# A change to a kernel

A Trainium2 kernel in raw Bass. Each change is traced through the code before it is run; then its result is given, and at the end why.

## The inputs

From the reference program:

~~~python
kernel_name = 'mk_recurrent_d2_jaxref_r8_4e01af'
~~~

The reference program's inputs, by name, type and shape:

~~~text
L0_attn_x: float32 [4, 1024, 128]
L0_attn_W_in: float32 [512, 128]
L0_attn_conv_w: float32 [256, 1, 4]
L0_attn_conv_b: float32 [256]
L0_attn_W_x: float32 [32, 256]
L0_attn_W_dt: float32 [256, 256]
L0_attn_b_dt: float32 [256]
L0_attn_A_log: float32 [16]
L0_attn_D_param: float32 [256]
L0_attn_W_out: float32 [128, 256]
L0_attn_ln_g: float32 [256]
L0_attn_ln_b: float32 [256]
L0_ffn_wg: float32 [128, 8]
L0_ffn_W: float32 [8, 128, 128]
L0_ffn_b: float32 [8, 128]
L1_attn_Wq: float32 [128, 128]
L1_attn_bq: float32 [128]
L1_attn_Wk: float32 [128, 128]
L1_attn_bk: float32 [128]
L1_attn_Wv: float32 [128, 128]
L1_attn_bv: float32 [128]
L1_attn_Wo: float32 [128, 128]
L1_attn_bo: float32 [128]
L1_ffn_gate_w: float32 [128, 8]
L1_ffn_w1: float32 [8, 128, 512]
L1_ffn_w2: float32 [8, 512, 128]
~~~

## The kernel

This version passes the check below. Parts that the changes do not touch are left out, as marked.

~~~python
from contextlib import ExitStack
import numpy as np
import concourse.bass as bass
from concourse import mybir
F32 = mybir.dt.float32
BF16 = mybir.dt.bfloat16
I32 = mybir.dt.int32
ALU = mybir.AluOpType
ACT = mybir.ActivationFunctionType
AX_X = mybir.AxisListType.X
P = 128
B, T, D = 4, 1024, 128
NBLK = T // P
HALF = T // 2
DI, NH2 = 256, 2
NS = 16
TAPS = 4
E = 8
CAP0 = B * T // E
K1 = 2 * T // E
H, HD = 16, 8
HG = 4
HID = 512
EPS = 1e-5
PARTS = 96
ONE_BITS = 29
def mixed_layers(nc, t, out):
    with ExitStack() as ctx:
        def sb(name, shape, dt=F32, stack=ctx):
            return stack.enter_context(nc.sbuf_tensor(name, shape, dt))
        def sem(name):
            return ctx.enter_context(nc.semaphore(name))
        ps = ctx.enter_context(nc.psum_tensor("ps", [P, 8, HALF], F32))
        def banks(b, n, parts=P):
            return ps[0:parts, b:b + n, :].rearrange("p b c -> p (b c)")
        def over(ap, axis, n):
            v = ap.unsqueeze(axis)
            shape = list(v.shape)
            shape[axis] = n
            return v.broadcast_to(shape)
# ... lines 41 to 63 left out
        def sb0(name, shape, dt=F32):
            return sb(name, shape, dt, l0)
# ... lines 66 to 89 left out
        hs = [sb0(f"hs{i}", [P, NH2, T]) for i in range(2)]
        hc = [sb0(f"hc{i}", [P, NH2, T]) for i in range(2)]
        c_sb = [sb0(f"c_sb{i}", [P, T]) for i in range(2)]
# ... lines 93 to 95 left out
        first = sb0("first", [P, NBLK])
# ... lines 97 to 114 left out
        q_op = sb("q_op", [PARTS, H, T], BF16)
        k_op = sb("k_op", [PARTS, H, T], BF16)
        big = [sb(f"big{i}", [P, HG, T]) for i in range(2)]
        v_tok = sb("v_tok", [P, NBLK, P])
        v_grp = sb("v_grp", [P, NBLK, HG, 32])
        top = sb("top", [P, H * NBLK])
        top_parts = sb("top_parts", [P, 3, P], BF16)
        top_rest = sb("top_rest", [P, P])
        o_T = sb("o_T", [P, T])
# ... lines 124 to 141 left out
        flat = [t_[:].rearrange("p h t -> p (h t)") for t_ in big]
# ... lines 143 to 145 left out
        acc = attT
        hid = [flat[0][:, j * T:(j + 1) * T] for j in range(4)]
        gate_sb = [flat[1][:, j * T:(j + 1) * T] for j in range(2)]
        grest = flat[1][0:PARTS, 2 * T:3 * T]
        gmid = flat[1][0:PARTS, 3 * T:3 * T + T // 2].bitcast(BF16)
        weighted = flat[1][:, 3 * T + HALF:4 * T]
        parts_dram = nc.dram_tensor("parts_dram", (2, 3, P, T), BF16, kind="Internal").ap()
        top_dram = nc.dram_tensor("top_dram", (3, H * NBLK, P), BF16, kind="Internal").ap()
        sems = {}
        def S(name):
            if name not in sems:
                sems[name] = sem(name)
            return sems[name]
# ... lines 159 to 166 left out
        N_LOADS = 16 * len(loads)
# ... lines 168 to 173 left out
        HID_AHEAD = 8
        EXP_AHEAD = 5
        TILE = (0, 1, 2, 0, 1, 2, 0, 1)
        LAG = (2, 2, 5, 3, 3, 3, 3, 3)
        conv_b, b_dt, ln_g, ln_b, d_par = (chan[:, i, :] for i in range(5))
        def alone(engine):
            engine.sem_inc(S("passed"), 1)
        block = ctx.enter_context(nc.Block())
        @block.sync
        def _(sp):
# ... lines 184 to 190 left out
            def store_parts(b, i):
                sp.wait_ge(S("qk_parts_ready"), 2 * b + i + 1)
                sp.dma_start(parts_dram[i].rearrange("j p t -> p j t"), qk_parts[i]).then_inc(S("parts_stored"), 16)
            with sp.Fori(0, B) as b:
# ... lines 195 to 199 left out
                for i in range(3):
                    for j in range(3):
                        r = (3 * i + j) * HD
                        sp.dma_start(q_op[r:r + HD], parts_dram[0, i].rearrange("(h d) t -> d h t", d=HD)).then_inc(S("ops_loaded"), 16)
                        sp.dma_start(k_op[r:r + HD], parts_dram[1, j].rearrange("(h d) t -> d h t", d=HD)).then_inc(S("ops_loaded"), 16)
                sp.wait_ge(S("top_parts_ready"), b + 1)
                sp.dma_start(top_dram.rearrange("j r q -> r j q"), top_parts[:]).then_inc(S("top_stored"), 16)
                sp.wait_ge(S("top_stored"), 16 * b + 16)
                sp.dma_start(q_op[72:75], top_dram.rearrange("j (h k) q -> j h (k q)", h=H)).then_inc(S("top_loaded"), 16)
                with sp.Fori(0, E // 2) as e2:
                    for i in range(2):
# ... lines 211 to 218 left out
        def _(pool):
# ... lines 220 to 222 left out
            i.then_inc(S("taps_ready"), 1)
            pool.sem_inc(S("hc_ready"), 2)
            def times_c(i, n):
                pool.wait_ge(S("scanned"), n + 3)
                pool.wait_ge(S("c_ready"), n + 2)
                pool.wait_ge(S("summed"), n + 1)
                nc.gpsimd.tensor_tensor(hc[i][:], hs[i][:], over(c_sb[i][:], 1, NH2),
                                        ALU.mult).then_inc(S("hc_ready"), 1)
            with pool.Fori(0, B) as b:
                pool.wait_ge(S("u1_ready"), b + 1)
                nc.gpsimd.tensor_tensor(hc[0][:], hs[1][:], dA[0][:], ALU.subtract).then_inc(S("lost_ready"), 1)
                with pool.Fori(0, NS // 2) as s2:
                    for i in range(2):
                        times_c(i, b * NS + s2 * 2 + i)
        @block.scalar
        def _(act):
            A = nc.scalar.activation
            act.wait_ge(S("w_loaded"), N_LOADS)
            A(a_exp[:], a_log[:], ACT.Exp).then_inc(S("a_exp_ready"), 1)
            act.sem_inc(S("c_ready"), 1)
            act.wait_ge(S("setup"), 1)
            def decay(i, s, n):
                act.wait_ge(S("scanned"), n + 1)
                act.wait_ge(S("dt_seen"), 1)
                A(dA[i][:, :, 1:], dt_[:, :, 1:], ACT.Exp, scale=a_neg[:, bass.ds(s, 1)]).then_inc(S("decay_ready"), 1)
            def keep_c(i, n):
                act.wait_ge(S("c_ps"), n + 1)
                act.wait_ge(S("hc_ready"), n + 1)
                A(c_sb[i][:], banks(2, 2), ACT.Copy).then_inc(S("c_ready"), 1)
            with act.Fori(0, B) as b:
                act.wait_ge(S("var_ready"), 2 * b + 1)
                A(std[:], mv[:, :, 1], ACT.Sqrt, bias=eps_col[:]).then_inc(S("std_ready"), 1)
                act.wait_ge(S("xnT_ps"), 2 * b + 1)
                A(xnT[:, TAPS - 1:], banks(0, 2), ACT.Copy).then_inc(S("xnT_ready"), 1)
                act.wait_ge(S("z_ps"), b + 1)
                A(zs[:].rearrange("p h t -> p (h t)"), banks(2, 4), ACT.Silu).then_inc(S("zs_ready"), 1)
# ... lines 259 to 291 left out
                act.wait_ge(S("yc_ready"), b + 1)
                A(dA[0][:], hs[1][:], ACT.Square).then_inc(S("sq_ready"), 1)
                act.wait_ge(S("yvar_ps"), b + 1)
                A(c_sb[0][:], banks(2, 2), ACT.Ln, bias=eps_col[:]).then_inc(S("lnvar"), 1)
                act.wait_ge(S("lnvar"), b + 1)
                A(c_sb[1][:], c_sb[0][:], ACT.Exp, scale=-0.5).then_inc(S("yrstd_ready"), 1)
                act.wait_ge(S("yn_ready"), b + 1)
                for h in range(NH2):
# ... lines 300 to 303 left out
                act.wait_ge(S("xnT_ps"), 2 * b + 2)
                A(xnT[:, TAPS - 1:], banks(0, 2), ACT.Copy).then_inc(S("xnT_ready"), 1)
                act.wait_ge(S("lg_ready"), 2 * b + 2)
                A(ex[:], lg[:], ACT.Exp).then_inc(S("ex_ready"), 1)
            act.sem_inc(S("hid_ready"), 2)
            act.sem_inc(S("gate_sb_ready"), 1)
            act.wait_ge(S("w1_loaded"), N_LOADS1)
            with act.Fori(0, B) as b:
                for i in range(2):
                    act.wait_ge(S("rot_ready"), 2 * b + i + 1)
                    A(qk_parts[i][:, 0, :], rot[i][0], ACT.Copy).then_inc(S("qk_part1"), 1)
                for i in range(2):
                    act.wait_ge(S("qk_rest"), 2 * b + i + 1)
                    A(qk_parts[i][:, 1, :], rot[i][1], ACT.Copy).then_inc(S("qk_part2"), 1)
                act.wait_ge(S("top_ps"), b + 1)
                A(top_parts[:, 0, :], ps[:, 0, 0:P], ACT.Copy).then_inc(S("top_part1"), 1)
                act.wait_ge(S("top_rest_ready"), b + 1)
                A(top_parts[:, 1, :], top_rest[:], ACT.Copy).then_inc(S("top_part2"), 1)
                with act.Fori(0, H // HG) as g:
                    with act.Fori(0, NBLK // 2) as k2:
                        for i in range(2):
                            m = b * 32 + g * 8 + k2 * 2 + i
                            act.wait_ge(S("pv_done"), m + 1)
                            for j in range(HG):
                                pos_ = i * HG + j
                                act.wait_ge(S("sT_ps"), m * HG + j + 1)
                                A(big[i][:, j, :], banks(2 * TILE[pos_], 2), ACT.Exp, scale=HD ** -0.5).then_inc(S("exp_done"), 1)
                    act.wait_ge(S("pv_done"), b * 32 + g * 8 + 8 + 2)
                    A(o_T[:], banks(6, 2), ACT.Copy).then_inc(S("o_ready"), 1)
                act.wait_ge(S("attT_ps"), b + 1)
                A(attT[:], banks(0, 2), ACT.Copy).then_inc(S("attT_ready"), 1)
                act.wait_ge(S("s1_ps"), b + 1)
                A(s1T[:], banks(2, 2), ACT.Identity, bias=b_qk[:, 4:5]).then_inc(S("s1_ready"), 1)
                act.wait_ge(S("gpadT_ps"), b + 1)
                A(gparts1[:], banks(0, 2, PARTS), ACT.Copy).then_inc(S("gpart1"), 1)
                act.wait_ge(S("grest_ready"), b + 1)
                A(gparts1[32:64, :], grest[32:64, :], ACT.Copy)
                A(gmid[64:96, :], grest[64:96, :], ACT.Copy).then_inc(S("gpart2"), 1)
                with act.Fori(0, E // 2) as e2:
                    for i in range(2):
                        n = b * E + e2 * 2 + i
                        act.wait_ge(S("gate1_ps"), n + 1)
                        act.wait_ge(S("acc_done"), 2 * n + 2)
                        A(gate_sb[i], banks(0, 2), ACT.Copy).then_inc(S("gate_sb_ready"), 1)
                        for u in range(4):
                            act.wait_ge(S("hid_ps"), 4 * n + u + 1)
                            act.wait_ge(S("hid_used"), 4 * n + u - 3 + HID_AHEAD)
                            A(hid[u], banks(2 + 2 * (u % 2), 2), ACT.Gelu_apprx_tanh).then_inc(S("hid_ready"), 1)
                act.wait_ge(S("acc_done"), 2 * E * b + 2 * E + 4)
                A(acc_bf[:], acc[:], ACT.Copy).then_inc(S("acc_bf_ready"), 1)
                act.wait_ge(S("acc_bf_ready"), b + 1)
                A(silu_bf[:], acc_bf[:], ACT.Silu).then_inc(S("silu_ready"), 1)
        @block.vector
        def _(dve):
            V = nc.vector
# ... lines 359 to 363 left out
            V.memset(gate0[:], 0.0)
            V.memset(taken[:], 0.0)
            dve.wait_ge(S("a_exp_ready"), 1)
            V.tensor_scalar(a_neg[:], a_exp[:], -1.0, None, ALU.mult).then_inc(S("setup"), 1)
            dve.sem_inc(S("scanned"), 2)
            dve.sem_inc(S("b_used"), 1)
            dve.sem_inc(S("parts_ready"), 1)
            dve.sem_inc(S("dt_seen"), 1)
            dve.wait_ge(S("x_loaded"), 16 * B)
            dve.wait_ge(S("w_loaded"), N_LOADS)
            def norm(b, n):
                for k in range(NBLK):
                    i = V.bn_stats(bn[:, k, :], x_all[:, b, k, :])
# ... lines 377 to 389 left out
            def router(b, n, bank, result):
                logits = ps[:, bank, 0:NBLK * E].rearrange("p (k e) -> p k e", e=E)
                dve.wait_ge(S("lg_ps"), n + 1)
                V.tensor_reduce(m8[:], logits, AX_X, ALU.max).then_inc(S("m8_ready"), 1)
                dve.wait_ge(S("m8_ready"), n + 1)
                V.tensor_tensor(lg[:], logits, over(m8[:], 2, E), ALU.subtract).then_inc(S("lg_ready"), 1)
                dve.wait_ge(S("ex_ready"), n + 1)
                V.tensor_reduce(s8[:], ex[:], AX_X, ALU.add).then_inc(S("s8_ready"), 1)
                dve.wait_ge(S("s8_ready"), n + 1)
                V.reciprocal(r8[:], s8[:]).then_inc(S("r8_ready"), 1)
                dve.wait_ge(S("r8_ready"), n + 1)
                V.tensor_tensor(result, ex[:], over(r8[:], 2, E), ALU.mult).then_inc(S("probs_ready"), 1)
                dve.wait_ge(S("probs_ready"), n + 1)
            def remainders(parts, n):
                dve.wait_ge(S("part1"), n + 1)
                dve.wait_ge(S("parts_ready"), n + 1)
                V.tensor_tensor(rest[:], banks(0, 2, PARTS), parts[:], ALU.subtract).then_inc(S("rest_ready"), 1)
                dve.wait_ge(S("rest_ready"), n + 1)
                dve.wait_ge(S("part2"), n + 1)
                V.tensor_tensor(parts[64:96, :], rest[64:96, :], mid[64:96, :], ALU.subtract).then_inc(S("parts_ready"), 1)
            def scan_step(i, n):
                dve.wait_ge(S("b_ps"), n + 1)
                dve.wait_ge(S("hc_ready"), n + 1)
                V.tensor_tensor(hs[i][:], dtx[:], over(banks(0, 2), 1, NH2), ALU.mult).then_inc(S("b_used"), 1)
                dve.wait_ge(S("b_used"), n + 2)
                dve.wait_ge(S("decay_ready"), n + 1)
                h = hs[i][:].rearrange("p h t -> p (h t)")
                V.tensor_tensor_scan(h, dA[i][:].rearrange("p h t -> p (h t)"), h, 0.0,
                                     ALU.mult, ALU.add).then_inc(S("scanned"), 1)
            with dve.Fori(0, B) as b:
                norm(b, 2 * b)
                router(b, 2 * b, 0, probs0[:])
                V.tensor_reduce(pmax[:], probs0[:], AX_X, ALU.max).then_inc(S("pmax_ready"), 1)
                dve.wait_ge(S("pmax_ready"), b + 1)
                V.tensor_tensor(eqw[:], probs0[:], over(pmax[:], 2, E), ALU.is_equal).then_inc(S("eq_ready"), 1)
                dve.wait_ge(S("eq_ready"), b + 1)
                V.tensor_tensor(eqw[:], eqw[:], over(rank_w[:], 1, NBLK), ALU.mult).then_inc(S("eqw_ready"), 1)
                dve.wait_ge(S("eqw_ready"), b + 1)
                V.tensor_reduce(first[:], eqw[:], AX_X, ALU.max).then_inc(S("first_ready"), 1)
                dve.wait_ge(S("first_ready"), b + 1)
                V.tensor_tensor(choice_bf[:], eqw[:], over(first[:], 2, E), ALU.is_equal).then_inc(S("choice_ready"), 1)
                V.tensor_tensor(choice[:], eqw[:], over(first[:], 2, E), ALU.is_equal).then_inc(S("choice_f32_ready"), 1)
                dve.wait_ge(S("pos_ps"), b + 1)
                V.tensor_tensor(pos[:], ps[:, 6, 0:NBLK * E].rearrange("p (k e) -> p k e", e=E),
                                over(taken[:], 1, NBLK), ALU.add).then_inc(S("pos_ready"), 1)
                dve.wait_ge(S("pos_ready"), b + 1)
                dve.wait_ge(S("choice_f32_ready"), b + 1)
                V.scalar_tensor_tensor(kept[:], pos[:], float(CAP0), choice[:], ALU.is_lt, ALU.mult).then_inc(S("kept_ready"), 1)
                V.tensor_tensor(taken[:], taken[:], ps[:, 7, 0:E], ALU.add)
                dve.wait_ge(S("kept_ready"), b + 1)
# ... lines 440 to 447 left out
                dve.wait_ge(S("u_ready"), b + 1)
                V.tensor_scalar(hs[1][:], dA[0][:], 1.0, -1.0, ALU.add, ALU.add).then_inc(S("u1_ready"), 1)
                remainders(gparts, 2 * b + 1)
                dve.wait_ge(S("ln_ready"), b + 1)
                V.tensor_tensor(hs[0][:], hs[0][:], dA[1][:], ALU.add).then_inc(S("relu_ln_ready"), 1)
                dve.wait_ge(S("lost_ready"), b + 1)
                dve.wait_ge(S("relu_ln_ready"), b + 1)
                for i in range(2):
                    V.memset(dA[i][:, :, 0:1], 0.0)
                V.tensor_tensor(dt_[:], hs[0][:], hc[0][:], ALU.subtract).then_inc(S("dt_ready"), 1)
                dve.wait_ge(S("dt_ready"), b + 1)
                V.tensor_tensor(dtx[:], dt_[:], xc[:], ALU.mult).then_inc(S("dtx_ready"), 1)
                for e in range(E):
                    dve.wait_ge(S("gate_ps"), b * E + e + 1)
                    dve.wait_ge(S("ffn_done"), b * E + e + 1)
                    V.tensor_tensor(xg[e % 2][:], xnT[:, TAPS - 1:], banks(2 + 2 * (e % 2), 2), ALU.mult).then_inc(S("xg_ready"), 1)
                with dve.Fori(0, NS // 2) as s2:
                    for i in range(2):
                        scan_step(i, b * NS + s2 * 2 + i)
                dve.wait_ge(S("ymean_ps"), b + 1)
                V.tensor_tensor(hs[1][:], hs[0][:], over(banks(0, 2), 1, NH2), ALU.subtract).then_inc(S("yc_ready"), 1)
                dve.wait_ge(S("yc_ready"), b + 1)
                dve.wait_ge(S("yrstd_ready"), b + 1)
                V.tensor_tensor(hc[0][:], hs[1][:], over(c_sb[1][:], 1, NH2), ALU.mult).then_inc(S("yn_ready"), 1)
                dve.wait_ge(S("yg_ready"), b + 1)
                for h in range(NH2):
                    i = V.scalar_tensor_tensor(hc[0][:, h, :], xc[:, h, :], d_par[:, h:h + 1], hc[1][:, h, :], ALU.mult, ALU.add)
                i.then_inc(S("yd_ready"), 1)
                dve.wait_ge(S("yd_ready"), b + 1)
                V.tensor_tensor(hc[1][:], hc[0][:], zs[:], ALU.mult).then_inc(S("mix_ready"), 1)
                dve.wait_ge(S("s0_ps"), b + 1)
                V.tensor_tensor(c_sb[0][:], s_gT[:], banks(0, 2), ALU.mult).then_inc(S("sg_ready"), 1)
                dve.wait_ge(S("sgT_ps"), b + 1)
                V.tensor_tensor(x_all[:, b].rearrange("p k d -> p (k d)"), x_all[:, b].rearrange("p k d -> p (k d)"),
# ... lines 482 to 490 left out
            V.memset(bit[:], 1 << ONE_BITS)
            V.memset(gpad[:], 0.0)
            V.memset(v_grp[:], 0.0).then_inc(S("setup1"), 1)
            dve.wait_ge(S("setup1"), 1)
            V.memset(v_grp[:, :, :, HD:HD + 1], 1.0).then_inc(S("setup1"), 1)
            dve.sem_inc(S("top_done"), 4)
            dve.sem_inc(S("acc_done"), 4)
            dve.sem_inc(S("thr_step"), 1)
            def by_block(ap):
                return over(ap, 2, NBLK)
            with dve.Fori(0, ONE_BITS + 1) as i:
                dve.wait_ge(S("thr_step"), i + 1)
                V.tensor_tensor(cand[:], thr[:], bit[:], ALU.bitwise_or).then_inc(S("cand_ready"), 1)
# ... lines 504 to 506 left out
                V.scalar_tensor_tensor(step[:], ps[:, 0, 0:B * E].rearrange("p (b e) -> p b e", e=E), float(K1), bit[:],
                                       ALU.is_ge, ALU.mult).then_inc(S("step_ready"), 1)
                dve.wait_ge(S("step_ready"), i + 1)
                V.tensor_scalar(bit[:], bit[:], 1, None, ALU.logical_shift_right)
# ... lines 511 to 515 left out
            V.tensor_scalar(need[:], ps[:, 0, 0:B * E].rearrange("p (b e) -> p b e", e=E), -1.0, float(K1),
                            ALU.mult, ALU.add).then_inc(S("need_ready"), 1)
            dve.wait_ge(S("need_ready"), 1)
            V.tensor_tensor(picked[:], ps[:, 1, 0:B * NBLK * E].rearrange("p (b k e) -> p b k e", b=B, e=E),
                            by_block(need[:]), ALU.is_lt).then_inc(S("need_ready"), 1)
            dve.wait_ge(S("need_ready"), 2)
            V.tensor_tensor(picked[:], picked[:], at_thr[:], ALU.mult).then_inc(S("need_ready"), 1)
            dve.wait_ge(S("need_ready"), 3)
            V.tensor_tensor(picked[:], picked[:], over_thr[:], ALU.add).then_inc(S("need_ready"), 1)
            dve.wait_ge(S("need_ready"), 4)
            V.tensor_tensor(gate1[:], picked[:], probs[:], ALU.mult).then_inc(S("need_ready"), 1)
            dve.wait_ge(S("need_ready"), 5)
            dve.wait_ge(S("w1_loaded"), N_LOADS1)
            with dve.Fori(0, B) as b:
                V.tensor_scalar(xT[:], xn1T_all[:, b, :], 1.0, None, ALU.mult).then_inc(S("xT_ready"), 1)
                for i in range(2):
                    dve.wait_ge(S("qk_ps"), 2 * b + i + 1)
                    V.scalar_tensor_tensor(rot[i][0], banks(4 * i, 2), b_qk[:, 2 * i:2 * i + 1], cos[:], ALU.add, ALU.mult)
                    V.scalar_tensor_tensor(rot[i][1], banks(4 * i + 2, 2), b_qk[:, 2 * i + 1:2 * i + 2], sin[:],
                                           ALU.add, ALU.mult).then_inc(S("halves_ready"), 1)
                    dve.wait_ge(S("halves_ready"), 2 * b + i + 1)
                    V.tensor_tensor(rot[i][0], rot[i][0], rot[i][1], ALU.add).then_inc(S("rot_ready"), 1)
# ... lines 538 to 544 left out
                    V.tensor_tensor(qk_parts[i][:, 2, :], rot[i][1], qk_parts[i][:, 1, :], ALU.subtract).then_inc(S("qk_parts_ready"), 1)
                dve.wait_ge(S("v_ps"), b + 1)
                V.tensor_tensor(v_tok[:], banks(0, 2).rearrange("p (k c) -> p k c", k=NBLK), over(b_v[:], 1, NBLK),
                                ALU.add).then_inc(S("v_ready"), 1)
                with dve.Fori(0, H) as h:
                    for k in range(NBLK):
                        dve.wait_ge(S("s_ps"), b * P + h * NBLK + k + 1)
                        V.tensor_reduce(top[:, bass.ds(h * NBLK + k, 1)], banks(2 * (k % 4), 2), AX_X, ALU.max).then_inc(S("top_done"), 1)
                dve.wait_ge(S("top_part1"), b + 1)
                V.tensor_tensor(top_rest[:], ps[:, 0, 0:P], top_parts[:, 0, :], ALU.subtract).then_inc(S("top_rest_ready"), 1)
                dve.wait_ge(S("top_rest_ready"), b + 1)
                dve.wait_ge(S("top_part2"), b + 1)
                V.tensor_tensor(top_parts[:, 2, :], top_rest[:], top_parts[:, 1, :], ALU.subtract).then_inc(S("top_parts_ready"), 1)
                dve.wait_ge(S("v_ready"), b + 1)
                alone(dve)
                with dve.Fori(0, H // HG) as g:
                    ng = b * 4 + g
                    dve.wait_ge(S("pv_done"), ng * 8 + 2)
                    V.tensor_scalar(v_grp[:, :, :, 0:HD],
                                    v_tok[:, :, bass.ds(g * HG * HD, HG * HD)].rearrange("p k (j d) -> p k j d", j=HG),
                                    1.0, None, ALU.mult).then_inc(S("v_grp_ready"), 1)
                    dve.wait_ge(S("o_ps"), ng + 1)
                    o = banks(0, 2).rearrange("p (k j c) -> p k j c", k=NBLK, j=HG)
                    V.reciprocal(rsum[:], o[:, :, :, HD]).then_inc(S("rsum_ready"), 1)
                    dve.wait_ge(S("rsum_ready"), ng + 1)
                    V.tensor_tensor(att[:, :, bass.ds(g * HG * HD, HG * HD)].rearrange("p k (j d) -> p k j d", j=HG),
                                    o[:, :, :, 0:HD], over(rsum[:], 3, HD), ALU.mult).then_inc(S("att_ready"), 1)
                for i in range(3):
                    j = V.tensor_scalar(gpad[:, :, 32 * i:32 * i + E], gate1[:, b], 1.0, None, ALU.mult)
                j.then_inc(S("gpad_ready"), 1)
                dve.wait_ge(S("gpart1"), b + 1)
                V.tensor_tensor(grest, banks(0, 2, PARTS), gparts1[:], ALU.subtract).then_inc(S("grest_ready"), 1)
                dve.wait_ge(S("grest_ready"), b + 1)
                dve.wait_ge(S("gpart2"), b + 1)
# ... lines 579 to 582 left out
                with dve.Fori(0, E // 2) as e2:
                    for i in range(2):
                        n = b * E + e2 * 2 + i
                        dve.wait_ge(S("gate_sb_ready"), n + 2)
                        for c in range(2):
                            cs = slice(c * HALF, (c + 1) * HALF)
                            dve.wait_ge(S("hid_used"), 4 * n + 2 * c + 2 + HID_AHEAD)
                            dve.wait_ge(S("acc_done"), 2 * n + c + 4)
                            V.tensor_tensor(weighted, ps[:, 6 + c, :], gate_sb[i][:, cs], ALU.mult).then_inc(S("weighted_ready"), 1)
                            dve.wait_ge(S("weighted_ready"), 2 * n + c + 1)
                            V.tensor_tensor(acc[:, cs], acc[:, cs], weighted, ALU.add).then_inc(S("acc_done"), 1)
                dve.wait_ge(S("silu_ready"), b + 1)
                dve.wait_ge(S("s1_ready"), b + 1)
                V.tensor_tensor(o_T[:], s1T[:], silu_bf[:], ALU.mult).then_inc(S("sg1_ready"), 1)
                dve.wait_ge(S("sg1_ps"), b + 1)
                xb = x_all[:, b].rearrange("p k d -> p (k d)")
                V.tensor_tensor(xb, xb, banks(0, 2), ALU.add).then_inc(S("out_ready"), 1)
        @block.tensor
        def _(pe):
            M = nc.tensor.matmul
# ... lines 603 to 605 left out
            pe.sem_inc(S("summed"), 2)
            pe.sem_inc(S("ffn_done"), 2)
            cols = [slice(c * HALF, (c + 1) * HALF) for c in range(2)]
            def turn(src, bank):
                for k in range(NBLK):
                    i = nc.tensor.transpose(ps[:, bank + k // 4, (k % 4) * P:(k % 4 + 1) * P], src(k), ident[:])
                return i
            def logits(wg, bank):
                for k in range(NBLK):
                    i = M(ps[:, bank, k * E:(k + 1) * E], xnT[:, TAPS - 1 + k * P:TAPS - 1 + (k + 1) * P], wg[:],
                          start=True, stop=True)
                i.then_inc(S("lg_ps"), 1)
            def spread(s, bank, done):
                for c in range(2):
                    i = M(ps[:, bank + c, :], pick[:, s, :], bc[:, cols[c]], start=True, stop=True)
                i.then_inc(S(done), 1)
            def steps_bc(s, n):
                pe.wait_ge(S("b_used"), n + 1)
                spread(s, 0, "b_ps")
                pe.wait_ge(S("c_ready"), n + 1)
                spread(s + NS, 2, "c_ps")
            def sum_states(i, n):
                pe.wait_ge(S("hc_ready"), n + 3)
                for h in range(NH2):
                    for c in range(2):
                        m = M(ps[:, 4 + 2 * h + c, :], ident[:], hc[i][:, h, cols[c]], start=False, stop=False,
                              skip_group_check=True)
                m.then_inc(S("summed"), 1)
            with pe.Fori(0, B) as b:
                pe.wait_ge(S("xn_ready"), 2 * b + 1)
                turn(lambda k: xn[:, k, :], 0).then_inc(S("xnT_ps"), 1)
                pe.wait_ge(S("xnT_ready"), 2 * b + 1)
                for h in range(NH2):
# ... lines 639 to 683 left out
                def gate_out(e):
                    if e >= 2:
                        pe.wait_ge(S("xg_ready"), b * E + e - 1)
                    for c in range(2):
                        i = M(ps[:, 2 + 2 * (e % 2) + c, :], pick[:, e, :], gparts[:, cols[c]], start=True, stop=True)
                    i.then_inc(S("gate_ps"), 1)
# ... lines 690 to 698 left out
                pe.wait_ge(S("s_g_ready"), b + 1)
                for k in range(4):
                    M(ps[:, 4 + k, :], zeros_bf[:, 0:P], zeros_bf[:], start=True, stop=False, skip_group_check=True)
                n0 = b * NS
                steps_bc(0, n0)
                steps_bc(1, n0 + 1)
                sum_states(0, n0)
                with pe.Fori(1, NS // 2) as s2:
                    for i in range(2):
                        steps_bc(s2 * 2 + i, n0 + s2 * 2 + i)
                        sum_states(1 - i, n0 + s2 * 2 + i - 1)
                sum_states(1, n0 + NS - 1)
                for src, bank, ready, done in ((hs[0], 0, "y_ready", "ymean_ps"), (dA[0], 2, "sq_ready", "yvar_ps")):
                    pe.wait_ge(S(ready), b + 1)
                    for c in range(2):
                        for k in range(NH2):
                            i = M(ps[:, bank + c, :], mean_w[:], src[:, k, cols[c]], start=(k == 0), stop=(k == NH2 - 1))
# ... lines 716 to 721 left out
                pe.wait_ge(S("sg_ready"), b + 1)
                turn(lambda k: c_sb[0][:, k * P:(k + 1) * P], 2).then_inc(S("sgT_ps"), 1)
                pe.wait_ge(S("xn_ready"), 2 * b + 2)
                turn(lambda k: xn[:, k, :], 0).then_inc(S("xnT_ps"), 1)
                pe.wait_ge(S("xnT_ready"), 2 * b + 2)
                pe.wait_ge(S("x1_ready"), b + 1)
                logits(wg1, 2)
            def count(what, bank):
                for k in range(NBLK):
                    i = M(ps[:, bank, 0:B * E].rearrange("p (b e) -> p b e", e=E), ones_bf[:], what[:, :, k, :],
                          start=(k == 0), stop=(k == NBLK - 1))
                return i
# ... lines 734 to 747 left out
            pe.sem_inc(S("pv_done"), 2)
            pe.sem_inc(S("exp_done"), EXP_AHEAD)
            pe.sem_inc(S("hid_used"), HID_AHEAD)
            with pe.Fori(0, B) as b:
# ... lines 752 to 765 left out
                with pe.Fori(0, H) as h:
                    for k in range(NBLK):
                        pe.wait_ge(S("top_done"), b * P + h * NBLK + k + 1)
                        for c in range(2):
                            m = M(ps[:, 2 * (k % 4) + c, :], q_op[:, h, k * P:(k + 1) * P], k_op[:, h, cols[c]],
                                  start=True, stop=True)
                        m.then_inc(S("s_ps"), 1)
                pe.wait_ge(S("top_done"), b * P + P + 4)
                nc.tensor.transpose(ps[:, 0, 0:P], top[:], ident[:]).then_inc(S("top_ps"), 1)
                pe.wait_ge(S("top_loaded"), 16 * b + 16)
                alone(pe)
                with pe.Fori(0, H // HG) as g:
                    ng = b * 4 + g
                    def scores(k, i):
                        for j in range(HG):
                            pos_ = i * HG + j
                            pe.wait_ge(S("exp_done"), (ng * 8 + k) * HG + j + 1 - LAG[pos_] + EXP_AHEAD)
                            for c in range(2):
                                m = M(ps[:, 2 * TILE[pos_] + c, :], k_op[:, g * HG + j, k * P:(k + 1) * P],
                                      q_op[:, g * HG + j, cols[c]], start=True, stop=True)
                            m.then_inc(S("sT_ps"), 1)
                    def sum_values(k, i):
                        pe.wait_ge(S("exp_done"), (ng * 8 + k) * HG + HG + EXP_AHEAD)
                        for c in range(2):
                            for j in range(HG):
                                m = M(ps[32 * j:32 * j + 32, 6 + c, :], v_grp[:, k, j, :], big[i][:, j, cols[c]],
                                      start=False, stop=False, skip_group_check=True)
                        m.then_inc(S("pv_done"), 1)
                    pe.wait_ge(S("v_grp_ready"), ng + 1)
                    for c in range(2):
                        M(ps[:, 6 + c, :], zeros_bf[:, 0:P], zeros_bf[:], start=True, stop=False, skip_group_check=True)
                    scores(0, 0)
                    for k in range(1, NBLK):
                        scores(k, k % 2)
                        sum_values(k - 1, (k - 1) % 2)
                    sum_values(NBLK - 1, 1)
                    pe.wait_ge(S("o_ready"), ng + 1)
                    turn(lambda k: o_T[:, k * P:(k + 1) * P], 0).then_inc(S("o_ps"), 1)
                    pe.wait_ge(S("att_ready"), ng + 1)
                turn(lambda k: att[:, k, :], 0).then_inc(S("attT_ps"), 1)
                pe.wait_ge(S("attT_ready"), b + 1)
                for c in range(2):
                    m = M(ps[:, 2 + c, :], w_o[:], attT[:, cols[c]], start=True, stop=True)
                m.then_inc(S("s1_ps"), 1)
                pe.wait_ge(S("gpad_ready"), b + 1)
# ... lines 811 to 818 left out
                    def hidden(i, u):
                        pe.wait_ge(S("hid_ready"), 4 * (n2 + i) + u + 1 - 2 + 2)
                        for q in range(2):
                            m = M(ps[:, 2 + 2 * (u % 2) + q, :], w1[i][:, (2 * (u % 2) + q) * P:(2 * (u % 2) + q + 1) * P],
                                  xT[:, cols[u // 2]], start=True, stop=True)
                        m.then_inc(S("hid_ps"), 1)
                    def down(i, u):
                        pe.wait_ge(S("hid_ready"), 4 * (n2 + i) + u + 1 + 2)
                        if u % 2 == 0:
                            pe.wait_ge(S("acc_done"), 2 * (n2 + i) + u // 2 + 3)
                        for q in range(2):
                            m = M(ps[:, 6 + u // 2, :], w2[i][:, 2 * (u % 2) + q, :], hid[u][:, cols[q]],
                                  start=(u % 2 == 0 and q == 0), stop=(u % 2 == 1 and q == 1))
                        m.then_inc(S("hid_used"), 1)
# ... lines 833 to 847 left out
def rotary_tables():
    inv = (np.float32(1.0) / np.float32(10000.0) ** (np.arange(0, HD, 2, dtype=np.float32) / np.float32(HD)))
    angle = np.arange(T, dtype=np.float32)[None, :] * inv[:, None].astype(np.float32)
    angle = np.tile(np.concatenate([angle, angle]), (H, 1)).astype(np.float32)
    sign = np.where(np.arange(P) % 2 == 0, -1.0, 1.0).astype(np.float32)[:, None]
    return {"cos": np.cos(angle), "sin": sign * np.sin(angle)}
def host_constants():
# ... lines 855 to 860 left out
    return {
# ... lines 862 to 867 left out
        "rank_w": np.tile(np.arange(E, 0, -1, dtype=np.float32), (P, 1)),
    }
def kernel(**inputs):
# ... lines 871 to 873 left out
    def halves(w):
        return w.reshape(2, P, -1).transpose(1, 0, 2)
# ... lines 876 to 904 left out
    aps = {k[3:]: nc.dram_tensor(k, v.shape, mybir.dt.from_np(v.dtype), kind="ExternalInput").ap()
           for k, v in arrays.items()}
    out = nc.dram_tensor("out", (B, T, D), F32, kind="ExternalOutput").ap()
# ... lines 908 to 911 left out
~~~

## The check

Each version is built for the chip and then run in the instruction-level simulator with its race detector on. The run must end, and the outputs must be finite and agree with the reference within bounds. A version can fail by a data race, a semaphore race, a deadlock, NaN or inf, wrong values, a read of memory that it has not written, or a refusal by the build. The simulator fills memory that was never written with NaN and refuses most reads of bytes that still belong to an earlier tile.

## Change 1, to the kernel above

~~~diff
--- before.py
+++ after.py
@@ -23,6 +23,7 @@
 HID = 512
 EPS = 1e-5
 PARTS = 96
+LOWEST = float(np.finfo(np.float32).min)
 ONE_BITS = 29
 def mixed_layers(nc, t, out):
     with ExitStack() as ctx:
@@ -149,6 +150,8 @@
         grest = flat[1][0:PARTS, 2 * T:3 * T]
         gmid = flat[1][0:PARTS, 3 * T:3 * T + T // 2].bitcast(BF16)
         weighted = flat[1][:, 3 * T + HALF:4 * T]
+        top_run = [flat[i][:, 0:T].rearrange("p (k t) -> p k t", k=2) for i in range(2)]
+        half_sb = [flat[i][:, 7 * HALF:8 * HALF] for i in range(2)]
         parts_dram = nc.dram_tensor("parts_dram", (2, 3, P, T), BF16, kind="Internal").ap()
         top_dram = nc.dram_tensor("top_dram", (3, H * NBLK, P), BF16, kind="Internal").ap()
         sems = {}
@@ -226,8 +229,7 @@
                 pool.wait_ge(S("scanned"), n + 3)
                 pool.wait_ge(S("c_ready"), n + 2)
                 pool.wait_ge(S("summed"), n + 1)
-                nc.gpsimd.tensor_tensor(hc[i][:], hs[i][:], over(c_sb[i][:], 1, NH2),
-                                        ALU.mult).then_inc(S("hc_ready"), 1)
+                nc.gpsimd.tensor_tensor(hc[i][:, 1], hs[i][:, 1], c_sb[i][:], ALU.mult).then_inc(S("hc_ready"), 1)
             with pool.Fori(0, B) as b:
                 pool.wait_ge(S("u1_ready"), b + 1)
                 nc.gpsimd.tensor_tensor(hc[0][:], hs[1][:], dA[0][:], ALU.subtract).then_inc(S("lost_ready"), 1)
@@ -315,21 +317,37 @@
                 for i in range(2):
                     act.wait_ge(S("qk_rest"), 2 * b + i + 1)
                     A(qk_parts[i][:, 1, :], rot[i][1], ACT.Copy).then_inc(S("qk_part2"), 1)
+                with act.Fori(0, H) as h:
+                    for k in range(NBLK):
+                        n = b * P + h * NBLK + k
+                        act.wait_ge(S("s_ps"), n + 1)
+                        act.wait_ge(S("top_done"), n + 3)
+                        A(half_sb[k % 2], ps[:, 2 * (k % 4) + 1, :], ACT.Copy).then_inc(S("s_half"), 1)
                 act.wait_ge(S("top_ps"), b + 1)
                 A(top_parts[:, 0, :], ps[:, 0, 0:P], ACT.Copy).then_inc(S("top_part1"), 1)
                 act.wait_ge(S("top_rest_ready"), b + 1)
                 A(top_parts[:, 1, :], top_rest[:], ACT.Copy).then_inc(S("top_part2"), 1)
-                with act.Fori(0, H // HG) as g:
-                    with act.Fori(0, NBLK // 2) as k2:
+                def exps(i, m):
+                    act.wait_ge(S("pv_done"), m + 1)
+                    for j in range(HG):
+                        act.wait_ge(S("sT_ps"), m * HG + j + 1)
+                        A(big[i][:, j, :], banks(2 * TILE[i * HG + j], 2), ACT.Exp, scale=HD ** -0.5).then_inc(S("exp_done"), 1)
+                def keep_o(ng):
+                    act.wait_ge(S("pv_done"), ng * 8 + 8 + 2)
+                    A(o_T[:], banks(6, 2), ACT.Copy).then_inc(S("o_ready"), 1)
+                def exp_group(g, first=False):
+                    m0 = (b * 4 + g) * 8
+                    exps(0, m0)
+                    if not first:
+                        keep_o(b * 4 + g - 1)
+                    exps(1, m0 + 1)
+                    with act.Fori(1, NBLK // 2) as k2:
                         for i in range(2):
-                            m = b * 32 + g * 8 + k2 * 2 + i
-                            act.wait_ge(S("pv_done"), m + 1)
-                            for j in range(HG):
-                                pos_ = i * HG + j
-                                act.wait_ge(S("sT_ps"), m * HG + j + 1)
-                                A(big[i][:, j, :], banks(2 * TILE[pos_], 2), ACT.Exp, scale=HD ** -0.5).then_inc(S("exp_done"), 1)
-                    act.wait_ge(S("pv_done"), b * 32 + g * 8 + 8 + 2)
-                    A(o_T[:], banks(6, 2), ACT.Copy).then_inc(S("o_ready"), 1)
+                            exps(i, m0 + k2 * 2 + i)
+                exp_group(0, first=True)
+                with act.Fori(1, H // HG) as g:
+                    exp_group(g)
+                keep_o(b * 4 + 3)
                 act.wait_ge(S("attT_ps"), b + 1)
                 A(attT[:], banks(0, 2), ACT.Copy).then_inc(S("attT_ready"), 1)
                 act.wait_ge(S("s1_ps"), b + 1)
@@ -367,6 +385,7 @@
             V.tensor_scalar(a_neg[:], a_exp[:], -1.0, None, ALU.mult).then_inc(S("setup"), 1)
             dve.sem_inc(S("scanned"), 2)
             dve.sem_inc(S("b_used"), 1)
+            dve.sem_inc(S("c_used"), 1)
             dve.sem_inc(S("parts_ready"), 1)
             dve.sem_inc(S("dt_seen"), 1)
             dve.wait_ge(S("x_loaded"), 16 * B)
@@ -407,10 +426,18 @@
                 dve.wait_ge(S("rest_ready"), n + 1)
                 dve.wait_ge(S("part2"), n + 1)
                 V.tensor_tensor(parts[64:96, :], rest[64:96, :], mid[64:96, :], ALU.subtract).then_inc(S("parts_ready"), 1)
-            def scan_step(i, n):
+            def times_c(i, n):
+                dve.wait_ge(S("c_ps"), n + 1)
+                dve.wait_ge(S("summed"), n + 1)
+                dve.wait_ge(S("scanned"), n + 3)
+                V.tensor_tensor(hc[i][:, 0], hs[i][:, 0], banks(2, 2), ALU.mult).then_inc(S("c_used"), 1)
+            def scan_step(i, n, first=False):
                 dve.wait_ge(S("b_ps"), n + 1)
                 dve.wait_ge(S("hc_ready"), n + 1)
+                dve.wait_ge(S("c_used"), n)
                 V.tensor_tensor(hs[i][:], dtx[:], over(banks(0, 2), 1, NH2), ALU.mult).then_inc(S("b_used"), 1)
+                if not first:
+                    times_c(1 - i, n - 1)
                 dve.wait_ge(S("b_used"), n + 2)
                 dve.wait_ge(S("decay_ready"), n + 1)
                 h = hs[i][:].rearrange("p h t -> p (h t)")
@@ -461,9 +488,12 @@
                     dve.wait_ge(S("gate_ps"), b * E + e + 1)
                     dve.wait_ge(S("ffn_done"), b * E + e + 1)
                     V.tensor_tensor(xg[e % 2][:], xnT[:, TAPS - 1:], banks(2 + 2 * (e % 2), 2), ALU.mult).then_inc(S("xg_ready"), 1)
-                with dve.Fori(0, NS // 2) as s2:
+                scan_step(0, b * NS, first=True)
+                scan_step(1, b * NS + 1)
+                with dve.Fori(1, NS // 2) as s2:
                     for i in range(2):
                         scan_step(i, b * NS + s2 * 2 + i)
+                times_c(1, b * NS + NS - 1)
                 dve.wait_ge(S("ymean_ps"), b + 1)
                 V.tensor_tensor(hs[1][:], hs[0][:], over(banks(0, 2), 1, NH2), ALU.subtract).then_inc(S("yc_ready"), 1)
                 dve.wait_ge(S("yc_ready"), b + 1)
@@ -494,6 +524,7 @@
             dve.wait_ge(S("setup1"), 1)
             V.memset(v_grp[:, :, :, HD:HD + 1], 1.0).then_inc(S("setup1"), 1)
             dve.sem_inc(S("top_done"), 4)
+            dve.sem_inc(S("top_out"), 2)
             dve.sem_inc(S("acc_done"), 4)
             dve.sem_inc(S("thr_step"), 1)
             def by_block(ap):
@@ -548,27 +579,40 @@
                                 ALU.add).then_inc(S("v_ready"), 1)
                 with dve.Fori(0, H) as h:
                     for k in range(NBLK):
-                        dve.wait_ge(S("s_ps"), b * P + h * NBLK + k + 1)
-                        V.tensor_reduce(top[:, bass.ds(h * NBLK + k, 1)], banks(2 * (k % 4), 2), AX_X, ALU.max).then_inc(S("top_done"), 1)
+                        n = b * P + h * NBLK + k
+                        dve.wait_ge(S("s_half"), n + 1)
+                        if k % 2 == 0:
+                            dve.wait_ge(S("top_out"), b * 64 + h * 4 + k // 2 + 1)
+                        V.tensor_tensor_scan(top_run[k // 2 % 2][:, k % 2, :], half_sb[k % 2], ps[:, 2 * (k % 4), :], LOWEST,
+                                             ALU.max, ALU.max).then_inc(S("top_done"), 1)
+                        if k % 2:
+                            dve.wait_ge(S("top_done"), n + 5)
+                            V.tensor_scalar(top[:, bass.ds(h * NBLK + k - 1, 2)], top_run[k // 2 % 2][:, :, HALF - 1], 1.0,
+                                            None, ALU.mult).then_inc(S("top_out"), 1)
                 dve.wait_ge(S("top_part1"), b + 1)
                 V.tensor_tensor(top_rest[:], ps[:, 0, 0:P], top_parts[:, 0, :], ALU.subtract).then_inc(S("top_rest_ready"), 1)
                 dve.wait_ge(S("top_rest_ready"), b + 1)
                 dve.wait_ge(S("top_part2"), b + 1)
                 V.tensor_tensor(top_parts[:, 2, :], top_rest[:], top_parts[:, 1, :], ALU.subtract).then_inc(S("top_parts_ready"), 1)
                 dve.wait_ge(S("v_ready"), b + 1)
-                alone(dve)
-                with dve.Fori(0, H // HG) as g:
-                    ng = b * 4 + g
-                    dve.wait_ge(S("pv_done"), ng * 8 + 2)
+                def group_v(g):
+                    dve.wait_ge(S("pv_done"), (b * 4 + g) * 8 + 2)
                     V.tensor_scalar(v_grp[:, :, :, 0:HD],
                                     v_tok[:, :, bass.ds(g * HG * HD, HG * HD)].rearrange("p k (j d) -> p k j d", j=HG),
                                     1.0, None, ALU.mult).then_inc(S("v_grp_ready"), 1)
+                def divide(g):
+                    ng = b * 4 + g
                     dve.wait_ge(S("o_ps"), ng + 1)
-                    o = banks(0, 2).rearrange("p (k j c) -> p k j c", k=NBLK, j=HG)
+                    o = banks(6, 2).rearrange("p (k j c) -> p k j c", k=NBLK, j=HG)
                     V.reciprocal(rsum[:], o[:, :, :, HD]).then_inc(S("rsum_ready"), 1)
                     dve.wait_ge(S("rsum_ready"), ng + 1)
                     V.tensor_tensor(att[:, :, bass.ds(g * HG * HD, HG * HD)].rearrange("p k (j d) -> p k j d", j=HG),
                                     o[:, :, :, 0:HD], over(rsum[:], 3, HD), ALU.mult).then_inc(S("att_ready"), 1)
+                group_v(0)
+                with dve.Fori(1, H // HG) as g:
+                    group_v(g)
+                    divide(g - 1)
+                divide(3)
                 for i in range(3):
                     j = V.tensor_scalar(gpad[:, :, 32 * i:32 * i + E], gate1[:, b], 1.0, None, ALU.mult)
                 j.then_inc(S("gpad_ready"), 1)
@@ -623,9 +667,11 @@
                 pe.wait_ge(S("b_used"), n + 1)
                 spread(s, 0, "b_ps")
                 pe.wait_ge(S("c_ready"), n + 1)
+                pe.wait_ge(S("c_used"), n + 1)
                 spread(s + NS, 2, "c_ps")
             def sum_states(i, n):
                 pe.wait_ge(S("hc_ready"), n + 3)
+                pe.wait_ge(S("c_used"), n + 2)
                 for h in range(NH2):
                     for c in range(2):
                         m = M(ps[:, 4 + 2 * h + c, :], ident[:], hc[i][:, h, cols[c]], start=False, stop=False,
@@ -702,11 +748,11 @@
                 n0 = b * NS
                 steps_bc(0, n0)
                 steps_bc(1, n0 + 1)
-                sum_states(0, n0)
                 with pe.Fori(1, NS // 2) as s2:
                     for i in range(2):
                         steps_bc(s2 * 2 + i, n0 + s2 * 2 + i)
-                        sum_states(1 - i, n0 + s2 * 2 + i - 1)
+                        sum_states(i, n0 + s2 * 2 + i - 2)
+                sum_states(0, n0 + NS - 2)
                 sum_states(1, n0 + NS - 1)
                 for src, bank, ready, done in ((hs[0], 0, "y_ready", "ymean_ps"), (dA[0], 2, "sq_ready", "yvar_ps")):
                     pe.wait_ge(S(ready), b + 1)
@@ -770,38 +816,49 @@
                             m = M(ps[:, 2 * (k % 4) + c, :], q_op[:, h, k * P:(k + 1) * P], k_op[:, h, cols[c]],
                                   start=True, stop=True)
                         m.then_inc(S("s_ps"), 1)
-                pe.wait_ge(S("top_done"), b * P + P + 4)
+                pe.wait_ge(S("top_out"), b * 64 + 64 + 2)
                 nc.tensor.transpose(ps[:, 0, 0:P], top[:], ident[:]).then_inc(S("top_ps"), 1)
                 pe.wait_ge(S("top_loaded"), 16 * b + 16)
-                alone(pe)
-                with pe.Fori(0, H // HG) as g:
-                    ng = b * 4 + g
-                    def scores(k, i):
+                def scores(g, k):
+                    i = k % 2
+                    for j in range(HG):
+                        n = ((b * 4 + g) * 8 + k) * HG + j
+                        pe.wait_ge(S("exp_done"), n + 1 - LAG[i * HG + j] + EXP_AHEAD)
+                        for c in range(2):
+                            m = M(ps[:, 2 * TILE[i * HG + j] + c, :], k_op[:, g * HG + j, k * P:(k + 1) * P],
+                                  q_op[:, g * HG + j, cols[c]], start=True, stop=True)
+                        m.then_inc(S("sT_ps"), 1)
+                def sum_values(g, k):
+                    pe.wait_ge(S("exp_done"), ((b * 4 + g) * 8 + k) * HG + HG + EXP_AHEAD)
+                    for c in range(2):
                         for j in range(HG):
-                            pos_ = i * HG + j
-                            pe.wait_ge(S("exp_done"), (ng * 8 + k) * HG + j + 1 - LAG[pos_] + EXP_AHEAD)
-                            for c in range(2):
-                                m = M(ps[:, 2 * TILE[pos_] + c, :], k_op[:, g * HG + j, k * P:(k + 1) * P],
-                                      q_op[:, g * HG + j, cols[c]], start=True, stop=True)
-                            m.then_inc(S("sT_ps"), 1)
-                    def sum_values(k, i):
-                        pe.wait_ge(S("exp_done"), (ng * 8 + k) * HG + HG + EXP_AHEAD)
-                        for c in range(2):
-                            for j in range(HG):
-                                m = M(ps[32 * j:32 * j + 32, 6 + c, :], v_grp[:, k, j, :], big[i][:, j, cols[c]],
-                                      start=False, stop=False, skip_group_check=True)
-                        m.then_inc(S("pv_done"), 1)
-                    pe.wait_ge(S("v_grp_ready"), ng + 1)
+                            m = M(ps[32 * j:32 * j + 32, 6 + c, :], v_grp[:, k, j, :], big[k % 2][:, j, cols[c]],
+                                  start=False, stop=False, skip_group_check=True)
+                    m.then_inc(S("pv_done"), 1)
+                def turn_o(g):
+                    pe.wait_ge(S("o_ready"), b * 4 + g + 1)
+                    turn(lambda k: o_T[:, k * P:(k + 1) * P], 6).then_inc(S("o_ps"), 1)
+                    pe.wait_ge(S("att_ready"), b * 4 + g + 1)
+                def score_group(g, first=False):
+                    scores(g, 0)
+                    if not first:
+                        sum_values(g - 1, NBLK - 1)
+                    scores(g, 1)
+                    if not first:
+                        turn_o(g - 1)
+                    pe.wait_ge(S("v_grp_ready"), b * 4 + g + 1)
                     for c in range(2):
                         M(ps[:, 6 + c, :], zeros_bf[:, 0:P], zeros_bf[:], start=True, stop=False, skip_group_check=True)
-                    scores(0, 0)
-                    for k in range(1, NBLK):
-                        scores(k, k % 2)
-                        sum_values(k - 1, (k - 1) % 2)
-                    sum_values(NBLK - 1, 1)
-                    pe.wait_ge(S("o_ready"), ng + 1)
-                    turn(lambda k: o_T[:, k * P:(k + 1) * P], 0).then_inc(S("o_ps"), 1)
-                    pe.wait_ge(S("att_ready"), ng + 1)
+                    sum_values(g, 0)
+                    for k in range(2, NBLK):
+                        scores(g, k)
+                        sum_values(g, k - 1)
+                score_group(0, first=True)
+                with pe.Fori(1, H // HG) as g:
+                    score_group(g)
+                sum_values(H // HG - 1, NBLK - 1)
+                turn_o(H // HG - 1)
+                pe.wait_ge(S("exp_done"), (b + 1) * P + EXP_AHEAD)
                 turn(lambda k: att[:, k, :], 0).then_inc(S("attT_ps"), 1)
                 pe.wait_ge(S("attT_ready"), b + 1)
                 for c in range(2):
~~~

### Trace

1. The hunks in order.
- `LOWEST` is a new constant.
- `top_run[i]` is bytes of `big[i]`, columns 0:1024 seen as [P,2,512]. `half_sb[i]` is columns 3584:4096.
- Pool `times_c` now computes only `hc[i][:, 1]`.
- ACT gains a score loop that copies bank 2*(k%4)+1 to `half_sb` and increments `s_half`. The exponent loop becomes `exps`, `keep_o` and `exp_group`.
- DVE sets `c_used` to 1. A new `times_c` writes `hc[i][:, 0]` from banks 2,3, and `scan_step` waits on `c_used`. The first pair of steps is peeled and a tail `times_c` is added.
- DVE sets `top_out` to 2. The row maximum becomes a scan plus a two-column copy. `alone` goes, and `group_v` and `divide` are shifted, reading banks 6,7.
- PE adds `c_used` waits and sums states one step later. Its top wait is now on `top_out`. The attention is skewed over groups, with the transpose going to banks 6,7.

2. State steps, counts. Initial values are scanned 2, b_used 1, c_used 1, hc_ready 2, summed 2, c_ready 1. At n=0, PE passes b_used 1, fills banks 0,1, then passes c_ready 1 and c_used 1 and fills 2,3. DVE passes `c_used >= 0` and multiplies (b_used 2), then scans (scanned 3). At n=1, PE raises b_ps to 2 and waits c_used 2. DVE multiplies, then `times_c(0, 0)` needs c_ps 1, summed 1 and scanned 3, all present, so c_used becomes 2 and PE continues. The b matmul precedes the c wait in `steps_bc`, so the circle does not close.

3. Middle and last trips. At n=2, PE waits c_used 3, which comes from `times_c(1, 1)` inside `scan_step(0, 2)`. That step needs b_ps 3 (already issued) and hc_ready 3 (Pool step 0), then summed 2 (initial). At n=3, `times_c(0, 2)` needs summed 3, which is `sum_states(0, 0)`, issued after steps 2 and before steps 3. At n=15, `times_c(0, 14)` needs summed 15. The tail `times_c(1, 15)` needs summed 16, the sum of step 13, issued in the last loop trip. The sums are 0..13 in the loop plus 14 and 15, which makes 16. c_used rises 15+1=16 a batch, matching n = b*16.

4. Are buffers reused early? `hs[i]` at step n was last read by step n-2. Pool's part is covered by hc_ready n+1 and DVE's by `dve.wait_ge(S("c_used"), n)`. `hc[i][:, 0]` at n waits summed n+1, which includes the sum of n-2. PE reads both halves only after hc_ready n+3 and c_used n+2. Banks 2,3 are overwritten after c_ready n+1 and c_used n+1, so both readers of n-1 are finished. The last sum waits hc_ready n0+18 and c_used n0+17, so the later variance matmul into banks 2,3 follows all reads.

5. Do ACT `keep_c` and DVE `times_c` read banks 2,3 together? `A(c_sb[i][:], banks(2, 2), ...)` and `V.tensor_tensor(hc[i][:, 0], hs[i][:, 0], banks(2, 2), ...)` both follow c_ps n+1. DVE never waits c_ready, so the two reads are not ordered. The Trainium skill, in "PSUM — Partial Sum Buffer", says ScalarE and VectorE reading one bank and quadrant at once raise a collision, reads included. That is a real hazard on silicon. As memory contents go, two reads conflict in nothing; whether this simulator's detector counts them is not shown. It remains open as the main risk.

6. ACT's order of `decay` and `keep_c` lies in left-out lines. c_ps for n now needs scan n-1, and so decay n-1. An order that puts decay n-1 ahead of keep_c n is enough, but it cannot be read here.

7. Row maximum. At n=0 ACT passes s_ps 1 and top_done 3 (initial 4), then copies bank 1 to `half_sb[0]`. DVE waits s_half 1 and top_out 1, and scans bank 0 with that half; top_done is 5. At n=1 the scan fills the other row, `top_done >= n + 5` = 6 is met, and the copy raises top_out to 3. At n=4, pair 2 waits top_out 3, so pair 0's output has been read before `top_run[0]` is reused. At n=127, pair 63 takes top_out to 66, which is PE's `b * 64 + 64 + 2` at b=0. ACT's top_done n+3 frees `half_sb[k%2]` from scan n-2. PE's top_done n+1 frees the bank pair from scan n-4, which itself followed ACT's copy through s_half.

8. Values and legality. With max and max from `LOWEST`, element 511 holds the maximum of both halves. Only one input is in PSUM, the other in SBUF, and all are fp32 at partition 0. ACT reads odd banks while DVE reads even ones. The outputs land in columns h*8+k-1 and h*8+k, in row order.

9. Do the overlays in `big` collide? The last batch's `hid[3]` and `weighted` share these bytes. ACT's first half copy follows s_ps, which PE raises after its earlier down matmuls, and `weighted` is read by DVE before the new q,k work. The exact place of `rot` is left out, but `store_parts` waits qk_parts_ready after DVE's last `rot` read, and the operands are loaded from that store before scores. Exponents start after PE has waited for top_out, and so after every `top_run` read.

10. Attention, group 0. `scores(0,0)` and `scores(0,1)` need at most exponent 4 of the group. `exps(1, 1)` needs pv_done 2, the initial value. Then come v_grp_ready, the zero matmuls, and sum 0 (pv_done 3). `scores(2)` at pos3 needs exponent 8, from `exps(0, 2)`, which needs pv_done 3: present. Score 3 needs pv_done 4 after sum 1, present too.

11. Boundary, group 1, m0=8. PE has issued sums 0..6, so pv_done is 9, enough for `exps(0, 8)`. Then sum 7 gives 10. `keep_o(0)` waits 0*8+10=10, as do `exps(1, 9)` and `group_v(1)`. PE's pos7 score needs exponent 4 of this group; ACT reaches it after `keep_o`, which needs only sum 7, already issued. `turn_o(0)` overwrites banks 6,7 after o_ready. `divide(0)` reads them, and PE's `att_ready` wait precedes the zero matmuls. `v_grp` is rewritten after sum 7. No cycle appears.

12. Are the lags still sound without the group drain? pos0 reuses tile 0 from pos6 (lag 2), pos1 reuses pos7 (2), pos2 reuses pos5 (5), the rest 3; this holds across groups. After the last group, `exp_done >= (b + 1) * P + 5` covers 128 exponents before banks 0,1 take `att`. `turn_o(3)` waits the fourth att_ready. The zero matmul with `start=True` clears bits left by the transposes.

13. The removed `alone` calls only increment `passed`; no printed wait reads it. Three more semaphores are a small addition.

14. Weighing: counts, lags and bank handovers all close. The riskiest access is DVE's direct read of banks 2,3; its writer side is closed by `pe.wait_ge(S("c_used"), n + 1)`, while the concurrent ACT read is only a read against a read. The forecast is a pass, with a bank conflict report as the main alternative.

Verdict before the run: it passes the check (chance of passing: 71 in 100).

### Result

The version failed with a data race.

~~~text
PsumBankConflict: PSUM bank conflict (core 0): DVE READ(ps) and the earlier Activation READ(ps) both use PSUM bank 2, partitions 0-31, and nothing orders them: the earlier instruction is Activation instruction #21 and engine DVE is only synchronized with Activation instructions through #20.
Prior Instruction I-313 : ACT Activation wait:S[hc_ready]>=R[Activation_tmp_302] out=[dt.float32@c_sb0_set:[[1024, 128], [1, 1024]]] in=[dt.float32@ps_set+1024:[[4096, 128], [1, 1024]], 0, 1, 0] func=ActivationFunctionType.Copy  update:S[c_ready]++1
Current Instruction I-999 : DVE TensorTensor wait:S[scanned]>=R[DVE_tmp_996] out=[dt.float32@hc0_set:[[2048, 128], [1, 1024]]] in=[dt.float32@hs0_set:[[2048, 128], [1, 1024]], dt.float32@ps_set+1024:[[4096, 128], [1, 1024]]] op=AluOpType.mult  update:S[c_used]++1
~~~

## Trying a fix

Step 5 found this fault: I-313 is ACT's `keep_c` copy of banks 2,3, and I-999 is DVE's `times_c` read of them. DVE has synchronized with Activation only through #20, while the copy is #21. A repair can order DVE after that copy, whose `c_ready` count for step n is n+2.

~~~diff
--- before.py
+++ after.py
@@ -429,4 +429,5 @@
             def times_c(i, n):
                 dve.wait_ge(S("c_ps"), n + 1)
+                dve.wait_ge(S("c_ready"), n + 2)
                 dve.wait_ge(S("summed"), n + 1)
                 dve.wait_ge(S("scanned"), n + 3)
~~~

`c_ready` starts at 1, so n+2 counts `keep_c` of step n. The next copy needs the next `c_ps`, which PE issues only after `c_used` n+2, so both directions are ordered. `keep_c` n needs Pool's step n-2, already scanned, so no circle shows. ACT's left-out order of `decay` and `keep_c` likely agrees. The main risk is a later fault in the row maximum or skewed attention, which this early stop hid. Chance of passing: 81 in 100.

The patched version passed the check.

The run confirms that waiting for `c_ready` n+2 orders DVE's read after ACT's copy, and that no later fault shows in the check; the patched version was not run on a chip. The patch cures the fault. It gives up only the overlap of the two reads in one state step, and it leaves the `c_ps` wait redundant, since the copy itself follows it. The forecast's word on ACT's order of `decay` and `keep_c` was a guess at left-out lines.

## Why change 1 failed

The deciding rule is in the Trainium skill, "PSUM — Partial Sum Buffer": two engines on one bank and quadrant at once collide, reads against reads included. Before the change only ACT read banks 2 and 3 in a state step, and Pool took C from `c_sb`. On a chip, overlapping accesses would give error status 1004 and mostly wrong data for the colliding readers.

The trace in hindsight. Step 5 had the pair and noted that "DVE never waits c_ready", but left the verdict open with "As memory contents go, two reads conflict in nothing". Step 14 then ranked it as "only a read against a read".

The assumption was that a race needs a write. The skill section cited in step 5 already names a read pair as a hazard, and the run shows that the check reports an unordered pair of reads as a data race.

Step 4 is correct on the overwrite of banks 2 and 3, but it orders only PE against the readers, not the two readers against each other. The semaphore counts of steps 2 and 3 hold, and the patched version adds one more wait to them without closing a circle.

To carry over. When a change gives a PSUM bank a second reading engine, check that a semaphore orders the two readers against each other, and not merely each of them after the PE write. Two reads of one bank and quadrant by different engines, with nothing ordering them, are a fault in themselves.
